# A change to a kernel

A Trainium2 kernel in raw Bass. Each change is traced through the code before it is run; then its result is given, and at the end why.

## The kernel

This version passes the check below. Parts that the changes do not touch are left out, as marked.

~~~python
from contextlib import ExitStack
import concourse.bass as bass
from concourse import mybir
P = 128
ALU = mybir.AluOpType
ACT = mybir.ActivationFunctionType
AX = mybir.AxisListType
F32 = mybir.dt.float32
BF16 = mybir.dt.bfloat16
I32 = mybir.dt.int32
U32 = mybir.dt.uint32
class Steps:
    def __init__(self, eng, sem, base=0):
        self.eng, self.sem, self.base, self.n = eng, sem, base, 0
# ... lines 15 to 23 left out
class Lanes:
    def __init__(self, eng, sem, lanes, base=0):
        self.eng, self.sem, self.base, self.n = eng, sem, base, 0
        self.last = [0] * lanes
    def __call__(self, lane, operation, *operands):
        self.join(lane)
        operation(*operands).then_inc(self.sem, 1)
        self.n += 1
        self.last[lane] = self.n
    def join(self, lane):
        if self.last[lane]:
            self.eng.wait_ge(self.sem, self.base + self.last[lane])
def staggered(eng, count, depth, stages, turn=2):
    def edge(steps):
        for i in steps:
            for lag, body in stages:
                if 0 <= i - lag < count:
                    body(i - lag, (i - lag) // turn, (i - lag) % turn)
    edge(range(depth))
    with eng.Fori(depth // turn, count // turn) as j:
        for s in range(turn):
            for lag, body in stages:
                body(j * turn + (s - lag), j + (s - lag) // turn, (s - lag) % turn)
    edge(range(count, count + depth))
def wait(eng, sem, value):
    if not (isinstance(value, int) and value <= 0):
        eng.wait_ge(sem, value)
def over(ap, n):
    return ap.unsqueeze(2).to_broadcast([ap.shape[0], ap.shape[1], n])
def row_sums(nc, lanes, parts):
    tt = nc.vector.tensor_tensor
    each = list(enumerate(parts))
    for l, (acc, src, out) in each:
        lanes(l, tt, acc, src[:, :, 0:16], src[:, :, 16:32], ALU.add)
    for i in range(2, parts[0][1].shape[2] // 16):
        for l, (acc, src, out) in each:
            lanes(l, tt, acc, acc, src[:, :, 16 * i:16 * i + 16], ALU.add)
    for l, (acc, src, out) in each:
        lanes(l, tt, acc[:, :, 0:4], acc[:, :, 0:4], acc[:, :, 4:8], ALU.add)
    for l, (acc, src, out) in each:
        lanes(l, tt, acc[:, :, 8:12], acc[:, :, 8:12], acc[:, :, 12:16], ALU.add)
    for l, (acc, src, out) in each:
        lanes(l, tt, acc[:, :, 0:4], acc[:, :, 0:4], acc[:, :, 8:12], ALU.add)
    for l, (acc, src, out) in each:
        lanes(l, tt, acc[:, :, 4:6], acc[:, :, 0:4:2], acc[:, :, 1:4:2], ALU.add)
    for l, (acc, src, out) in each:
        lanes(l, tt, out, acc[:, :, 4], acc[:, :, 5], ALU.add)
    for l, _ in each:
        lanes.join(l)
def square_sums(nc, lanes, parts):
    tt = nc.vector.tensor_tensor
# ... lines 75 to 86 left out
    for l, _, _, _ in each:
        lanes.join(l)
def exact_root(nc, step, a, y, w):
    tt, ts, stt = nc.vector.tensor_tensor, nc.vector.tensor_scalar, nc.vector.scalar_tensor_tensor
# ... lines 91 to 111 left out
    sb = lambda name, shape, dt=F32: ctx.enter_context(nc.sbuf_tensor(name, shape, dt))
    sem = lambda name: nc.alloc_semaphore(name=name)
# ... lines 114 to 122 left out
    ident = sb("ln_ident", [P, P])
# ... lines 124 to 129 left out
    chain = sem("ln_chain")
# ... lines 131 to 184 left out
        def _(pool):
            set_identity(nc, pool, ident, id0, id_ok)
            pool.wait_ge(centred, TG)
            nc.gpsimd.tensor_tensor(sq[:, 0:TG], c[:, 0:TG, :], c[:, 0:TG, :], ALU.mult).then_inc(sq_ok, 1)
            for t in range(T):
                pool.wait_ge(hi_ok, t + 1)
                nc.gpsimd.tensor_tensor(lo[:, t % 4, :], q0[:, t % 4, :], hi[:, t % 4, :],
                                        ALU.subtract).then_inc(lo_ok, 1)
        @block.tensor
        def _(pe):
            pe.wait_ge(id_ok, 1)
            pe.wait_ge(mask_ok, 1)
            nc.tensor.transpose(pk[0:T, 0:P], st[:, MASK, :], ident[:]).then_inc(turned, 1)
# ... lines 198 to 255 left out
    sb = lambda name, shape, dt=F32: ctx.enter_context(nc.sbuf_tensor(name, shape, dt))
    ps = lambda name, shape, dt=F32: ctx.enter_context(nc.psum_tensor(name, shape, dt))
    sem = lambda name: nc.alloc_semaphore(name=name)
    K = C // P
    CH = 512
    TT = CH // P
    NCH = T // CH
    D = C // HEADS
    E = w["Wr"].shape[1]
# ... lines 265 to 267 left out
    ident = sb("b_ident", [P, P])
# ... lines 269 to 281 left out
    top = sb("b_top", [1, B, 8])
    idx = sb("b_idx", [1, B, 8], U32)
    xc = sb("b_xc", [P, 2, TT, C])
    xT = sb("b_xT", [P, 2, K, CH])
# ... lines 286 to 292 left out
    pT = ps("b_pT", [P, K, CH])
    pq = ps("b_pq", [P, 2, CH])
    pv = ps("b_pv", [P, 2, 2, C])
    pg = ps("b_pg", [1, B, E])
    w_in = sem("b_w_in")
# ... lines 298 to 303 left out
    chain = sem("b_chain")
# ... lines 305 to 310 left out
    pq_ok = sem("b_pq_ok")
    pv_ok = sem("b_pv_ok")
# ... lines 313 to 324 left out
    N = B * NCH
# ... lines 326 to 377 left out
        def _(pool):
            nc.gpsimd.memset(ident[:], 0.0).then_inc(ident_a, 1)
            pool.wait_ge(ident_a, 1)
            nc.gpsimd.affine_select(out=ident[:], in_=ident[:], compare_op=ALU.not_equal, fill=1.0, base=0,
                                    pattern=[[-1, P]], channel_multiplier=1).then_inc(ident_ok, 1)
            nc.gpsimd.memset(va[:], 0.0).then_inc(ident_a, 1)
            pool.wait_ge(ident_a, 2)
            nc.gpsimd.memset(va[:, :, :, D:D + 1], 1.0).then_inc(va_set, 1)
            def load(n, u, s):
                wait(pool, t_ok, n - 1)
                pool.dma_start(xc[:, s], xn_t[:, tiles_of(u, s), :]).then_inc(xc_in[s], 16)
            staggered(pool, N, 2, [(0, load)])
# ... lines 390 to 522 left out
def attention(nc, qs_dram, ks_dram, vs_dram, kbias_dram, mask_dram, att_dram, B, T, C, HEADS, HV, ctx):
    sb = lambda name, shape, dt=F32: ctx.enter_context(nc.sbuf_tensor(name, shape, dt))
    ps = lambda name, shape, dt=F32: ctx.enter_context(nc.psum_tensor(name, shape, dt))
    sem = lambda name: nc.alloc_semaphore(name=name)
# ... lines 527 to 531 left out
    KT = T // P
# ... lines 533 to 542 left out
    groups = []
# ... lines 544 to 550 left out
    NG, N1 = len(groups), len(first)
    last = [max(g for g in range(NG) if groups[g][0] == qb) for qb in range(NB)]
# ... lines 553 to 584 left out
    prob = sb("c_prob", [P, 2, HQ, QB])
# ... lines 586 to 597 left out
    att = sb("c_att", [P, NQ, KT, HQ * D])
# ... lines 599 to 601 left out
    pm = ps("c_pm", [P, QB])
# ... lines 603 to 616 left out
    take_ok = sem("c_take_ok")
    turn_ok = sem("c_turn_ok")
    att_ok = sem("c_att_ok")
    chain = sem("c_chain")
# ... lines 621 to 631 left out
    with nc.Block() as block:
        @block.sync
        def _(sp):
            def load(m, s):
                for hh in range(HQ):
                    h = m * HQ + hh
                    sp.dma_start(qa[0:6 * D, s, hh, :], qs_dram[bass.ds(h * (6 * D), 6 * D)]).then_inc(qk_in[hh], 16)
                    sp.dma_start(ka[0:6 * D, s, hh, :], ks_dram[bass.ds(h * (6 * D), 6 * D)]).then_inc(qk_in[hh], 16)
                    sp.dma_start(ka[6 * D:6 * D + 1, s, hh, :],
                                 kbias_dram[bass.ds(m * HQ + hh, 1)]).then_inc(qk_in[hh], 16)
                sp.dma_start(vh[:, s], vs_dram[bass.ds(m, 1)][0]).then_inc(v_in[s], 16)
# ... lines 643 to 750 left out
        def _(act):
            def body(n, s, steps, turn):
                for kind, g, hh in steps:
                    if kind != "score":
                        continue
                    u = g * HQ + hh
                    w = sum(p[2] for p in groups[g][1])
                    act.wait_ge(score_ok, n * (NG * HQ) + (u + 1))
                    if hh == 0:
                        act.wait_ge(values_ok, n * NG + max(g - 1, 0))
                    nc.scalar.activation(prob[:, g % 2, hh, 0:w], pst[:, u % NS, 0:w], ACT.Exp).then_inc(exp_ok, 1)
            quads(act, body)
        @block.vector
        def _(dve):
# ... lines 765 to 771 left out
            def run(n, m, s, steps):
                for kind, a, hh in steps:
# ... lines 774 to 791 left out
                    elif kind == "take":
                        dve.wait_ge(values_ok, n * NG + (last[a] + 1))
                        dve.wait_ge(turn_ok, n * NB + a)
                        nc.vector.tensor_copy(osb[:], po[:]).then_inc(take_ok, 1)
                    elif kind == "turn":
                        dve.wait_ge(turn_ok, n * NB + (a + 1))
# ... lines 798 to 802 left out
                        step(tt(rec[:], rec[:], over(qm, HQ), ALU.mult))
                        dst = att[:, bass.ds(n, 1)] if not isinstance(n, int) else att[:, n:n + 1]
                        dst = dst[:, 0, a * 4:a * 4 + 4, :].rearrange("p t (h d) -> p t h d", d=D)
                        tt(dst, o[:, :, :, 0:D], rec[:].unsqueeze(3).to_broadcast([P, 4, HQ, D]),
# ... lines 807 to 813 stand in the diff
    K, TT = C // P, 4
    CH = TT * P
    NCH = T // CH
    NQ = 4
# ... lines 818 to 837 stand in the diff
    var_ok = [sem(f"d_var_ok{i}") for i in range(2)]
# ... lines 839 to 880 stand in the diff
                def body(n, u, s):
                    act.wait_ge(var_ok[i], n + 1)
                    nc.scalar.activation(rt[:, i, s], va[:, i, s], ACT.Sqrt).then_inc(root_ok[i], 1)
# ... lines 884 to 902 stand in the diff
            tt, ts = nc.vector.tensor_tensor, nc.vector.tensor_scalar
            def steps(i, n, per_chunk):
                return Steps(dve, chain[i], n * per_chunk)
            def statistics(step, src, i, s, eps):
                for t in range(TT):
                    ins = nc.vector.bn_stats(stats[:, i, t, :], src[:, t, :])
                step(ins)
                me, qe, mo, qo = (stats[:, i, :, j] for j in (1, 2, 4, 5))
# ... lines 911 to 918 left out
            def normalise(step, src, dst, i, s, n):
                root, one = rc[:, i, s], rt[:, i, s]
# ... lines 921 to 924 left out
                step(tt(root, root, one, ALU.add))
                step(ts(root, root, 0.5, None, ALU.mult))
                step(nc.vector.reciprocal(nq[:, i, s], root))
                for t in range(TT):
                    ins = ts(dst[:, t, :], src[:, t, :], mv[:, i, s, t, 0:1], nq[:, i, s, t:t + 1], ALU.subtract, ALU.mult)
# ... lines 930 to 937 stand in the diff
                dve.wait_ge(o_ok, n + 1)
                statistics(step, o[:, s], 0, s, 1e-8)
            def normed_attention(n, u, s):
                normalise(steps(1, n, 5), o[:, s], o[:, s], 0, s, n).then_inc(normed, 1)
                dve.wait_ge(normed, n + 1)
                tt(o[:, s], o[:, s], G[:].unsqueeze(1).to_broadcast([P, TT, C]), ALU.mult).then_inc(gm_ok, 1)
            def sum_up(n, u, s):
                dve.wait_ge(nb_ok, n + 1)
# ... lines 946 to 1116 stand in the diff
    sem = lambda name: nc.alloc_semaphore(name=name)
    BM = QL.shape[1]
    H8 = P // D
    hm = sb("l_hm", [P, H8])
    ones2 = sb("l_ones2", [P, P])
    ident = sb("l_ident", [P, P])
# ... lines 1123 to 1129 left out
    chain, chain_p = sem("l_chain"), sem("l_chain_p")
    hm_ok, q_ok, s2_ok, d_ok, e_ok = (sem(f"l_{n}") for n in ("hm_ok", "q_ok", "s2_ok", "d_ok", "e_ok"))
    k2_ok, cs_ok, bd_ok, t_ok, cm_ok, kt_ok = (sem(f"l_{n}") for n in ("k2_ok", "cs_ok", "bd_ok", "t_ok", "cm_ok", "kt_ok"))
    id0, id_ok = sem("l_id0"), sem("l_id_ok")
    tt, ts = nc.vector.tensor_tensor, nc.vector.tensor_scalar
# ... lines 1135 to 1170 left out
        def _(act):
            act.wait_ge(d_ok, 1)
            nc.scalar.activation(e2[:], d2[:], ACT.Exp).then_inc(e_ok, 1)
            act.wait_ge(t_ok, 1)
            nc.scalar.copy(KTb[:], pt[:]).then_inc(kt_ok, 1)
            act.wait_ge(kt_ok, 1)
# ... lines 1177 to 1203 left out
def kernel3(nc, qbd, KT, V1, tbd, B, T, M, NPR, ctx):
    sb = lambda name, shape, dt=F32: ctx.enter_context(nc.sbuf_tensor(name, shape, dt))
    ps = lambda name, shape, dt=F32: ctx.enter_context(nc.psum_tensor(name, shape, dt))
    sem = lambda name: nc.alloc_semaphore(name=name)
    NT = T // P
    HT = T // 2
    BM = NPR // 4
    ident = sb("t_ident", [P, P])
# ... lines 1212 to 1232 left out
    DEPTH = 4
    with nc.Block() as block:
# ... lines 1235 to 1305 left out
        def _(dve):
# ... lines 1307 to 1320 left out
            def divide(n, bm, r):
# ... lines 1322 to 1325 left out
                nc.vector.reciprocal(rs[:, s:s + 1], rs[:, s:s + 1]).then_inc(rs_ok, 1)
                wait(dve, rs_ok, n * 2 + 2)
                wait(dve, w_ok, n + 1)
                nc.vector.tensor_scalar(tsc[:], pw[:, 0:32], rs[:, s:s + 1], None, ALU.mult).then_inc(ts_ok, 1)
                wait(dve, ts_ok, n + 1)
                dst = tbd[:, bass.ds(n, 1), :][:, 0]
# ... lines 1332 to 1338 stand in the diff
    NG = NPR // 4
    At, X = (sb(f"i_{n}", [P, NPR, P]) for n in ("At", "X"))
# ... lines 1341 to 1348 stand in the diff
    id0, id_ok, eye_ok, mm_ok, dv_ok, ac_ok, w_ok = (
        sem(f"i_{n}") for n in ("id0", "id_ok", "eye_ok", "mm_ok", "dv_ok", "ac_ok", "w_ok"))
# ... lines 1351 to 1356 stand in the diff
                sp.dma_start(comb_dram[:, i * n * P:(i + 1) * n * P].rearrange("e (t q) -> t e q", q=P), cT[:, i, :]).then_inc(comb_out, 16)
            sp.wait_ge(comb_out, 16 * NTR)
        @block.gpsimd
        def _(pool):
            set_identity(nc, pool, eye, id0, id_ok)
            pool.wait_ge(id_ok, 1)
            for i, v in enumerate((7.0, 15.0, 13.0)):
                nc.gpsimd.tensor_scalar(eyes[:, i, :], eye[:], v, None, ALU.mult).then_inc(eye_ok, 1)
        @block.tensor
        def _(pe):
            with pe.Fori(0, ITERS) as it:
                plan = ((KTb, Vb), (Vb, KTb), (At, X), (At, X), (VTb, B3), (B3, VTb))
                for i, (lhs, rhs) in enumerate(plan):
                    for g in range(NG):
# ... lines 1371 to 1375 left out
                        else:
                            pe.wait_ge(dv_ok, it * (3 * NG) + ((dv - 1) * NG + g + 1))
                            pe.wait_ge(ac_ok, it * (3 * NG) + ((ac - 1) * NG + g + 1))
                        if i == 5:
                            pe.wait_ge(dv_ok, it * (3 * NG) + (2 * NG + g + 1))
# ... lines 1381 to 1384 left out
                        mm.then_inc(mm_ok, 1)
            pe.wait_ge(ac_ok, ITERS * 3 * NG)
            pe.wait_ge(dv_ok, ITERS * 3 * NG)
            for n in range(NPR):
# ... lines 1389 to 1394 stand in the diff
            mm.then_inc(turned, 1)
        @block.scalar
        def _(act):
            with act.Fori(0, ITERS) as it:
                for i, dst, scale in ((1, At, 1.0), (4, Vb, 0.25), (5, VTb, 0.25)):
                    for g in range(NG):
                        act.wait_ge(mm_ok, it * (6 * NG) + (i * NG + g + 1))
                        nc.scalar.activation(dst[:, g * 4:g * 4 + 4, :], pm[:, (i % 2) * NG + g], ACT.Copy,
                                             scale=scale).then_inc(ac_ok, 1)
            act.wait_ge(w_ok, 1)
            nc.scalar.copy(W[:].rearrange("p n e -> p (n e)"), pm[:, 0].rearrange("p a b -> p (a b)")).then_inc(ac_ok, 1)
            act.wait_ge(ac_ok, ITERS * 3 * NG + 1)
# ... lines 1407 to 1419 stand in the diff
    sb = lambda name, shape, dt=F32: ctx.enter_context(nc.sbuf_tensor(name, shape, dt))
    ps = lambda name, shape, dt=F32: ctx.enter_context(nc.psum_tensor(name, shape, dt))
    sem = lambda name: nc.alloc_semaphore(name=name)
    assert B == 2
    K = C // P
    H8, H = P // D, C // D
    NT = T // P
    N, DEPTH = B * NT, 8
    hm = sb("k_hm", [P, H8])
    kbd = sb("k_kbd", [P, B * K, H8, M])
    ident = sb("k_ident", [P, P])
# ... lines 1431 to 1438 left out
    x1 = sb("k_x1", [P, 2, C])
# ... lines 1440 to 1442 left out
    pv = ps("k_pv", [P, K, P])
    po = ps("k_po", [P, 512])
    id0, id_ok, hm_ok, w_in, kbd_ok, chain_p, max_ok, sum_ok = (
        sem(f"k_{n}") for n in ("id0", "id_ok", "hm_ok", "w_in", "kbd_ok", "chain_p", "max_ok", "sum_ok"))
    q_ok, s_ok, d_ok, e_ok, r_ok, n_ok, t_ok, ta_ok, v_ok, va_ok, o_ok, x2_ok = (
        sem(f"k_{n}") for n in ("q_ok", "s_ok", "d_ok", "e_ok", "r_ok", "n_ok", "t_ok", "ta_ok", "v_ok", "va_ok", "o_ok", "x2_ok"))
# ... lines 1449 to 1456 left out
            def load(n, u, s):
                wait(sp, x2_ok, n - 1)
                sp.dma_start(x1[:, s], at(x1_dram, n, u, s)).then_inc(x_in[s], 16)
            def store(n, u, s):
                wait(sp, x2_ok, n + 1)
                sp.dma_start(at(x2_dram, n, u, s), x2[:, s]).then_inc(x_out[s], 16)
# ... lines 1463 to 1555 left out
    sb = lambda name, shape: ctx.enter_context(nc.sbuf_tensor(name, shape, F32))
    g, u = (sb(n, [P, C // P, E + NSH, I]) for n in ("x_g", "x_u"))
    d = sb("x_d", [P, E + NSH, C])
    w_in = nc.alloc_semaphore(name="x_w_in")
    def load(eng):
        for e0, n, gs, us, ds in ((0, E, gw, uw, dw), (E, NSH, sgw, suw, sdw)):
            eng.dma_start(g[:, :, e0:e0 + n, :], gs.rearrange("(k p) e i -> p k e i", p=P)).then_inc(w_in, 16)
            eng.dma_start(u[:, :, e0:e0 + n, :], us.rearrange("(k p) e i -> p k e i", p=P)).then_inc(w_in, 16)
            eng.dma_start(d[:, e0:e0 + n, :], ds).then_inc(w_in, 16)
    return g, u, d, w_in, load
def experts(nc, xT, g, u, d, w_in, comb_dram, x2_dram, out_dram, N, C, I, E, NSH, ctx):
    sb = lambda name, shape, dt=F32: ctx.enter_context(nc.sbuf_tensor(name, shape, dt))
    ps = lambda name, shape, dt=F32: ctx.enter_context(nc.psum_tensor(name, shape, dt))
    sem = lambda name: nc.alloc_semaphore(name=name)
    K, CH, TT = C // P, 512, 4
    NCH = N // CH
# ... lines 1572 to 1578 left out
    py = ps("x_py", [P, 2, TT, C])
# ... lines 1580 to 1589 left out
        def _(sp):
            def body(s, c, t):
                sp.wait_ge(o_ok, c * 2)
                sp.dma_start(cb[:, s], comb_dram[:, bass.ds(c * CH, CH)].unsqueeze(0).to_broadcast([P, E, CH])).then_inc(cb_in[s], 16)
                sp.dma_start(x2[:, s], tiled(x2_dram)[:, bass.ds(c * TT, TT), :]).then_inc(cb_in[s], 16)
            chunks(sp, body)
        @block.gpsimd
        def _(pool):
            def body(s, c, t):
                pool.wait_ge(cb_in[s], t * 32 + 32)
                for e in range(E):
                    pool.wait_ge(s_ok, c * EA + (e + 1))
                    nc.gpsimd.tensor_tensor(sg[:, e % 2], sg[:, e % 2], cb[:, s, e], ALU.mult).then_inc(m_ok, 1)
            chunks(pool, body)
# ... lines 1604 to 1660 left out
def two_layers(nc, x, Wq, bq, Wk, bk, Wv, bv, gamma, beta, Wr, br, W1, b1, W2, b2, w_qkv, w_proj, router_wT, e_bias,
               gate_w, up_w, down_w, sh_gate_w, sh_up_w, sh_down_w, out):
    B, T, C = x.shape
    N = B * T
    HEADS, HV = 16, 32
    DA = C // HEADS
    NQ = B * HEADS // 4
    NPR = B * HEADS // 2
    M, ITERS = 64, 6
    E, GROUPS, TOP_GROUPS, TOP_K, SCALE = 16, 4, 2, 4, 2.5
    I = gate_w.shape[2]
    NSH = sh_gate_w.shape[1]
    flat = lambda a: a.rearrange("b t c -> (b t) c")
    dram = lambda name, shape, dt=F32: nc.dram_tensor(name, shape, dt).ap()
    xn = dram("s_xn", [N, C])
# ... lines 1676 to 1680 left out
    ffn = dram("s_ffn", [N, C])
    att = dram("s_att", [P, NQ, T // P, 4 * DA])
    x1 = dram("s_x1", [N, C])
    x2 = dram("s_x2", [N, C])
    comb_rows = dram("s_comb", [E, N])
    w = dict(Wq=Wq, Wk=Wk, Wv=Wv, bq=bq, bk=bk, bv=bv, Wr=Wr, br=br, W1=W1, b1=b1, W2=W2, b2=b2)
    rows = lambda a: a.rearrange("c s t -> (c s) t")
    with nc.cleanup_on_exit():
        with ExitStack() as c:
            norm_exact(nc, flat(x), xn, mask, kbias, B, N // P, C, c)
        with ExitStack() as c:
            project_and_ffn(nc, xn, w, qs, ks, vs, ffn, B, T, C, HEADS, HV, c)
        with ExitStack() as c:
            attention(nc, rows(qs), rows(ks), vs, kbias, mask, att, B, T, C, HEADS, HV, c)
# ... lines 1695 to 1702 stand in the diff
                KS = sb("KS", [P, B * C // P, M])
                W = sb("W", [P, NPR, 32])
                with ExitStack() as k23:
                    s2 = lambda name, shape: k23.enter_context(nc.sbuf_tensor(name, shape, F32))
                    comb = s2("comb", [P, N // P, E])
                    tbd = s2("tbd", [P, NPR, 32])
                    k2T, inv, invT = (s2(n, [P, NPR, P]) for n in ("k2T", "inv", "invT"))
                    with ExitStack() as kv:
                        s3 = lambda name, shape: kv.enter_context(nc.sbuf_tensor(name, shape, F32))
                        KT = s3("KT", [P, B * C // P, T])
                        V1 = s3("V1", [P, B, NPR // B, T // P, 32])
# ... lines 1714 to 1728 stand in the diff
                    kernel1(nc, QT, KS, W, w_proj, x1, x2, load, B, T, C, M, DA, c)
                with ExitStack() as c:
                    experts(nc, xT, g, u, d, w_in, comb_rows, x2, flat(out), N, C, I, E, NSH, c)
_INS = ['L0_attn_x', 'L0_attn_Wq', 'L0_attn_bq', 'L0_attn_Wk', 'L0_attn_bk', 'L0_attn_Wv', 'L0_attn_bv',
# ... lines 1733 to 1735 left out
def kernel(**inputs):
# ... lines 1737 to 1741 left out
    C = a['L0_attn_x'].shape[2]
# ... lines 1743 to 1751 left out
    for name in _INS:
        v = _np.ascontiguousarray(a[name])
        arrays[f"in_{name}_dram"] = v
        args.append(nc.dram_tensor(f"in_{name}_dram", v.shape, _mybir.dt.from_np(v.dtype), kind="ExternalInput").ap())
    shape = a['L0_attn_x'].shape
    args.append(nc.dram_tensor("out_0_dram", shape, _mybir.dt.float32, kind="ExternalOutput").ap())
# ... lines 1758 to 1760 left out
~~~

## The check

Each version is built for the chip and then run in the instruction-level simulator with its race detector on. The run must end, and the outputs must be finite and agree with the reference within bounds. A version can fail by a data race, a semaphore race, a deadlock, NaN or inf, wrong values, a read of memory that it has not written, or a refusal by the build. The simulator fills memory that was never written with NaN and refuses most reads of bytes that still belong to an earlier tile.

## Change 1, to the kernel above

~~~diff
--- before.py
+++ after.py
@@ -807,7 +807,8 @@
                            ALU.mult).then_inc(att_ok, 1)
             run(None, 0, 0, prologue)
             quads(dve, lambda n, s, steps, turn: run(n, beside(n, steps), s, steps))
-def join(nc, x_dram, xn_dram, att_dram, ffn_dram, gamma, beta, x1_dram, xT, B, T, C, ctx):
+def join_and_project(nc, x_dram, xn_dram, att_dram, ffn_dram, gamma, beta, x1_dram, wqkv, router_w, xT, QT, KT, V1,
+                     QL, KL, prob, spare, B, T, C, M, ctx):
     sb = lambda name, shape, dt=F32: ctx.enter_context(nc.sbuf_tensor(name, shape, dt))
     ps = lambda name, shape, dt=F32: ctx.enter_context(nc.psum_tensor(name, shape, dt))
     sem = lambda name: nc.alloc_semaphore(name=name)
@@ -818,20 +819,30 @@
     G = sb("d_gamma", [P, C])
     Bt = sb("d_beta", [P, C])
     ident = sb("d_ident", [P, P])
-    x = sb("d_x", [P, 2, TT, C])
+    chunk_view = lambda t: t[:].rearrange("p a b -> p (a b)").rearrange("p (s t c) -> p s t c", s=2, t=TT)
+    x, ff, x1, y1 = (chunk_view(t) for t in spare)
     xn = sb("d_xn", [P, 2, TT, C])
     at = sb("d_at", [P, 2, NQ, TT, C // NQ])
-    ff = sb("d_ff", [P, 2, TT, C])
     o = sb("d_o", [P, 2, TT, C])
-    xf = sb("d_xf", [P, 2, TT, C])
-    nb = sb("d_nb", [P, 2, TT, C])
-    x1 = sb("d_x1", [P, 2, TT, C])
-    y1 = sb("d_y1", [P, 2, TT, C])
     stats = sb("d_stats", [P, 2, TT, 6])
     mv = sb("d_mv", [P, 2, 2, TT, 2])
     va, rt, rc, nq = (sb(f"d_{n}", [P, 2, 2, TT]) for n in ("va", "rt", "rc", "nq"))
-    pT = ps("d_pT", [P, 2, K, CH])
+    NR, E = prob.shape[1], prob.shape[2]
+    NP = C // 32
+    L = T // M
+    w = sb("e_w", [P, K, 3 * C])
+    rw = sb("e_rw", [P, K, E])
+    xs = sb("e_xs", [P, K, CH])
+    pT = ps("d_pT", [P, K, CH])
+    pq = ps("e_pq", [P, 2, CH])
+    pv = ps("e_pv", [P, 2, 2, C])
+    pl = ps("e_pl", [P, NR, E])
+    wp_in, xs_ok, xT_ok = sem("e_w_in"), sem("e_xs_ok"), sem("e_xT_ok")
+    l_ok, prob_ok = sem("e_logits"), sem("e_prob")
+    pq_ok, pv_ok = sem("e_pq_ok"), sem("e_pv_ok")
+    q_ok, k_ok, v_ok, ls_ok = sem("e_q_ok"), sem("e_k_ok"), sem("e_v_ok"), sem("e_ls_ok")
     w_in, id0, id_ok = sem("d_w_in"), sem("d_id0"), sem("d_id_ok")
+    rest_in = [sem(f"d_rest_in{i}") for i in range(2)]
     in_ok = [sem(f"d_in{i}") for i in range(2)]
     chain = [sem(f"d_chain{i}") for i in range(4)]
     o_ok, normed = sem("d_o_ok"), sem("d_normed")
@@ -839,42 +850,42 @@
     root_ok = [sem(f"d_root_ok{i}") for i in range(2)]
     xf_ok, gm_ok, nb_ok = sem("d_xf_ok"), sem("d_gm_ok"), sem("d_nb_ok")
     x1_ok, y1_ok = sem("d_x1_ok"), sem("d_y1_ok")
-    turn_ok, take_ok = sem("d_turn_ok"), sem("d_take_ok")
+    turn_ok = sem("d_turn_ok")
     x1_out = [sem(f"d_x1_out{i}") for i in range(2)]
-    N, DEPTH = B * NCH, 4
+    N, DEPTH = B * NCH, 6
     place = lambda a, u, s: a.rearrange("(n p) c -> p n c", p=P)[:, bass.ds((u + s * NCH) * TT, TT), :]
     with nc.Block() as block:
         @block.sync
         def _(sp):
             sp.dma_start(G[:], gamma.unsqueeze(0).to_broadcast([P, C])).then_inc(w_in, 16)
             sp.dma_start(Bt[:], beta.unsqueeze(0).to_broadcast([P, C])).then_inc(w_in, 16)
-            def load(n, u, s):
-                wait(sp, xf_ok, n - 1)
+            sp.dma_start(w[:], wqkv.rearrange("(k p) n -> p k n", p=P)).then_inc(wp_in, 16)
+            sp.dma_start(rw[:], router_w.rearrange("(k p) e -> p k e", p=P)).then_inc(wp_in, 16)
+            def load_attention(n, u, s):
                 wait(sp, o_ok, n - 1)
-                for dst, src in ((x, x_dram), (xn, xn_dram), (ff, ffn_dram)):
-                    sp.dma_start(dst[:, s], place(src, u, s)).then_inc(in_ok[s], 16)
+                sp.dma_start(xn[:, s], place(xn_dram, u, s)).then_inc(in_ok[s], 16)
                 for q in range(NQ):
                     sp.dma_start(at[:, s, q], att_dram[:, s * NQ + q, bass.ds(u * TT, TT), :]).then_inc(in_ok[s], 16)
-            def store(n, u, s):
-                sp.wait_ge(x1_ok, n + 1)
-                sp.dma_start(place(x1_dram, u, s), x1[:, s]).then_inc(x1_out[s], 16)
-            staggered(sp, N, DEPTH, [(0, load), (2, store)])
-            for s in range(2):
-                sp.wait_ge(x1_out[s], 16 * N // 2)
+            def load_rest(n, u, s):
+                wait(sp, x1_ok, n - 1)
+                sp.dma_start(x[:, s], place(x_dram, u, s)).then_inc(rest_in[s], 16)
+                sp.dma_start(ff[:, s], place(ffn_dram, u, s)).then_inc(rest_in[s], 16)
+            staggered(sp, N, DEPTH, [(0, load_attention), (1, load_rest)])
         @block.gpsimd
         def _(pool):
             set_identity(nc, pool, ident, id0, id_ok)
             pool.wait_ge(w_in, 32)
             def add_experts(n, u, s):
-                pool.wait_ge(in_ok[s], u * 112 + 112)
-                wait(pool, x1_ok, n - 1)
-                nc.gpsimd.tensor_tensor(xf[:, s], x[:, s], ff[:, s], ALU.add).then_inc(xf_ok, 1)
+                pool.wait_ge(rest_in[s], u * 32 + 32)
+                nc.gpsimd.tensor_tensor(x[:, s], x[:, s], ff[:, s], ALU.add).then_inc(xf_ok, 1)
             def add_beta(n, u, s):
                 pool.wait_ge(gm_ok, n + 1)
-                wait(pool, x1_ok, n - 1)
-                nc.gpsimd.tensor_tensor(nb[:, s], o[:, s], Bt[:].unsqueeze(1).to_broadcast([P, TT, C]),
+                nc.gpsimd.tensor_tensor(o[:, s], o[:, s], Bt[:].unsqueeze(1).to_broadcast([P, TT, C]),
                                         ALU.add).then_inc(nb_ok, 1)
-            staggered(pool, N, DEPTH, [(0, add_experts), (1, add_beta)])
+            def keep(n, u, s):
+                pool.wait_ge(xs_ok, n + 1)
+                nc.gpsimd.tensor_copy(xT[:, :, bass.ds((u + s * NCH) * CH, CH)], xs[:]).then_inc(xT_ok, 1)
+            staggered(pool, N, DEPTH, [(1, add_beta), (1, add_experts), (4, keep)])
         @block.scalar
         def _(act):
             def root(i):
@@ -884,19 +895,63 @@
                 return body
             def take(n, u, s):
                 act.wait_ge(turn_ok, n + 1)
-                nc.scalar.copy(xT[:, :, bass.ds((u + s * NCH) * CH, CH)], pT[:, s]).then_inc(take_ok, 1)
-            staggered(act, N, DEPTH, [(0, root(0)), (2, root(1)), (3, take)])
+                wait(act, l_ok, n)
+                wait(act, xT_ok, n)
+                nc.scalar.copy(xs[:], pT[:]).then_inc(xs_ok, 1)
+            def take_products(n, u, s):
+                for i in range(2):
+                    act.wait_ge(pq_ok, n * 4 + (i + 1))
+                    nc.scalar.activation(QT[:, s * K + i, bass.ds(u * CH, CH)], pq[:, i, :], ACT.Copy,
+                                         scale=0.25).then_inc(q_ok, 1)
+                for i in range(2):
+                    act.wait_ge(pv_ok, n * 2 + (i + 1))
+                    dst = V1[:, s, :, bass.ds(u * TT + 2 * i, 2), :].rearrange("p q t e -> p t q e")
+                    nc.scalar.copy(dst, pv[:, i].rearrange("p t (q e) -> p t q e", q=NP)).then_inc(v_ok, 1)
+            def store(n, u, s):
+                act.wait_ge(x1_ok, n + 1)
+                act.dma_start(place(x1_dram, u, s), x1[:, s]).then_inc(x1_out[s], 16)
+            staggered(act, N, DEPTH, [(0, root(0)), (2, root(1)), (2, store), (4, take_products), (3, take)])
+            for s in range(2):
+                act.wait_ge(x1_out[s], 16 * N // 2)
+            act.wait_ge(l_ok, N)
+            nc.scalar.activation(prob[:], pl[:], ACT.Sigmoid).then_inc(prob_ok, 1)
         @block.tensor
         def _(pe):
             pe.wait_ge(id_ok, 1)
             def turn(n, u, s):
                 pe.wait_ge(y1_ok, n + 1)
-                wait(pe, take_ok, n - 1)
+                wait(pe, xs_ok, n)
                 for k in range(K):
                     for t in range(TT):
-                        mm = nc.tensor.transpose(pT[:, s, k, t * P:(t + 1) * P], y1[:, s, t, k * P:(k + 1) * P], ident[:])
+                        mm = nc.tensor.transpose(pT[:, k, t * P:(t + 1) * P], y1[:, s, t, k * P:(k + 1) * P], ident[:])
                 mm.then_inc(turn_ok, 1)
-            staggered(pe, N, DEPTH, [(3, turn)])
+            def products(n, u, s):
+                pe.wait_ge(xs_ok, n + 1)
+                for i in range(4):
+                    if i < 2:
+                        wait(pe, k_ok, n * 2 + (i - 1))
+                        wait(pe, ls_ok, n * 4 + (i - 1))
+                    else:
+                        pe.wait_ge(q_ok, n * 2 + (i - 1))
+                    for k in range(K):
+                        mm = nc.tensor.matmul(pq[:, i % 2, :], w[:, k, i * P:(i + 1) * P], xs[:, k, :],
+                                              start=(k == 0), stop=(k == K - 1))
+                    mm.then_inc(pq_ok, 1)
+                for t in range(TT):
+                    if t % 2 == 0:
+                        wait(pe, v_ok, n * 2 + (t // 2 - 1))
+                    for k in range(K):
+                        mm = nc.tensor.matmul(pv[:, t // 2, t % 2, :], xs[:, k, t * P:(t + 1) * P], w[:, k, 2 * C:],
+                                              start=(k == 0), stop=(k == K - 1))
+                    if t % 2 == 1:
+                        mm.then_inc(pv_ok, 1)
+                for t in range(TT):
+                    for k in range(K):
+                        mm = nc.tensor.matmul(pl[:, bass.ds((u + s * NCH) * TT + t, 1), :][:, 0], xs[:, k, t * P:(t + 1) * P],
+                                              rw[:, k, :], start=(k == 0), stop=(k == K - 1))
+                mm.then_inc(l_ok, 1)
+            pe.wait_ge(wp_in, 32)
+            staggered(pe, N, DEPTH, [(3, turn), (4, products)])
         @block.vector
         def _(dve):
             dve.wait_ge(w_in, 32)
@@ -930,8 +985,8 @@
                 return ins
             def attended(n, u, s):
                 step = steps(0, n, 3)
-                dve.wait_ge(in_ok[s], u * 112 + 112)
-                wait(dve, nb_ok, n - 1)
+                dve.wait_ge(in_ok[s], u * 80 + 80)
+                wait(dve, x1_ok, n - 1)
                 ins = tt(o[:, s].rearrange("p t (q e) -> p q t e", q=NQ), at[:, s],
                          xn[:, s].rearrange("p t (q e) -> p q t e", q=NQ), ALU.add)
                 ins.then_inc(o_ok, 1)
@@ -946,171 +1001,25 @@
                 dve.wait_ge(xf_ok, n + 1)
                 wait(dve, x1_out[s], u * 16)
                 wait(dve, y1_ok, n - 1)
-                tt(x1[:, s], nb[:, s], xf[:, s], ALU.add).then_inc(x1_ok, 1)
+                tt(x1[:, s], o[:, s], x[:, s], ALU.add).then_inc(x1_ok, 1)
                 dve.wait_ge(x1_ok, n + 1)
                 statistics(steps(2, n, 3), x1[:, s], 1, s, 1e-5)
             def second_norm(n, u, s):
                 wait(dve, turn_ok, n - 1)
                 normalise(steps(3, n, 5), x1[:, s], y1[:, s], 1, s, n).then_inc(y1_ok, 1)
-            staggered(dve, N, DEPTH, [(2, sum_up), (0, attended), (1, normed_attention), (3, second_norm)])
-def project(nc, wqkv, xT, QT, KT, V1, QL, KL, router_w, e_bias, comb, GR, TOPG, TOPK, SCALE, B, T, C, M, ctx):
-    sb = lambda name, shape, dt=F32: ctx.enter_context(nc.sbuf_tensor(name, shape, dt))
-    ps = lambda name, shape, dt=F32: ctx.enter_context(nc.psum_tensor(name, shape, dt))
-    sem = lambda name: nc.alloc_semaphore(name=name)
-    K, TT, CH = C // P, 4, 512
-    NCH = T // CH
-    NR, E = comb.shape[1], comb.shape[2]
-    EG = E // GR
-    NP = C // 32
-    L = T // M
-    w = sb("e_w", [P, K, 3 * C])
-    xs = sb("e_xs", [P, 2, K, CH])
-    pq = ps("e_pq", [P, 4, CH])
-    pv = ps("e_pv", [P, 2, 2, C])
-    rw = sb("e_rw", [P, K, E])
-    pl = ps("e_pl", [P, NR, E])
-    w_in, xs_ok = sem("e_w_in"), sem("e_xs_ok")
-    eb = sb("r_eb", [P, E])
-    prob, sc = (sb(f"r_{n}", [P, NR, E]) for n in ("prob", "sc"))
-    rank, tmp = (sb(f"r_{n}", [P, 2, NR, E]) for n in ("rank", "tmp"))
-    gs = sb("r_gs", [P, NR, GR])
-    s1 = sb("r_s1", [P, NR])
-    chain = sem("r_chain")
-    r_in, l_done, p_done = sem("e_r_in"), sem("e_logits"), sem("e_prob")
-    pq_ok, pv_ok = sem("e_pq_ok"), sem("e_pv_ok")
-    q_ok, k_ok, v_ok, l_ok = sem("e_q_ok"), sem("e_k_ok"), sem("e_v_ok"), sem("e_l_ok")
-    N = B * NCH
-    with nc.Block() as block:
-        @block.sync
-        def _(sp):
-            sp.dma_start(rw[:], router_w.rearrange("(k p) e -> p k e", p=P)).then_inc(r_in, 16)
-            sp.dma_start(eb[:], e_bias.unsqueeze(0).to_broadcast([P, E])).then_inc(r_in, 16)
-            sp.dma_start(w[:], wqkv.rearrange("(k p) n -> p k n", p=P)).then_inc(w_in, 16)
-        @block.gpsimd
-        def _(pool):
-            def copy(n, u, s):
-                wait(pool, pv_ok, n * 2 - 2)
-                nc.gpsimd.tensor_copy(xs[:, s], xT[:, :, bass.ds(u * CH + s * T, CH)]).then_inc(xs_ok, 1)
-            staggered(pool, N, 2, [(0, copy)])
-        @block.tensor
-        def _(pe):
-            pe.wait_ge(r_in, 32)
-            for t in range(NR):
-                for k in range(K):
-                    mm = nc.tensor.matmul(pl[:, t, :], xT[:, k, t * P:(t + 1) * P], rw[:, k, :], start=(k == 0), stop=(k == K - 1))
-            mm.then_inc(l_done, 1)
-            pe.wait_ge(w_in, 16)
-            def products(n, u, s):
-                for i in range(4):
-                    wait(pe, (q_ok, k_ok)[i // 2], n * 2 + (i % 2 - 1))
-                    wait(pe, l_ok, n * 4 + (i - 3))
-                    for k in range(K):
-                        mm = nc.tensor.matmul(pq[:, i, :], w[:, k, i * P:(i + 1) * P], xT[:, k, bass.ds(u * CH + s * T, CH)],
-                                              start=(k == 0), stop=(k == K - 1))
-                    mm.then_inc(pq_ok, 1)
-                wait(pe, xs_ok, n + 1)
-                for t in range(TT):
-                    if t % 2 == 0:
-                        wait(pe, v_ok, n * 2 + (t // 2 - 1))
-                    for k in range(K):
-                        mm = nc.tensor.matmul(pv[:, t // 2, t % 2, :], xs[:, s, k, t * P:(t + 1) * P], w[:, k, 2 * C:],
-                                              start=(k == 0), stop=(k == K - 1))
-                    if t % 2 == 1:
-                        mm.then_inc(pv_ok, 1)
-            staggered(pe, N, 2, [(0, products)])
-        @block.scalar
-        def _(act):
-            def take(n, u, s):
-                for i in range(2):
-                    act.wait_ge(pq_ok, n * 4 + (i + 1))
-                    nc.scalar.activation(QT[:, s * K + i, bass.ds(u * CH, CH)], pq[:, i, :], ACT.Copy,
-                                         scale=0.25).then_inc(q_ok, 1)
-                for i in range(2):
-                    act.wait_ge(pv_ok, n * 2 + (i + 1))
-                    dst = V1[:, s, :, bass.ds(u * TT + 2 * i, 2), :].rearrange("p q t e -> p t q e")
-                    nc.scalar.copy(dst, pv[:, i].rearrange("p t (q e) -> p t q e", q=NP)).then_inc(v_ok, 1)
-            act.wait_ge(l_done, 1)
-            nc.scalar.activation(prob[:], pl[:], ACT.Sigmoid).then_inc(p_done, 1)
-            staggered(act, N, 2, [(0, take)])
-        @block.vector
-        def _(dve):
-            def take(n, u, s):
+            def take_products(n, u, s):
                 for i in range(4):
                     if i < 2:
                         dve.wait_ge(q_ok, n * 2 + (i + 1))
                         src = QT[:, s * K + i, bass.ds(u * CH, CH)]
                     else:
                         dve.wait_ge(pq_ok, n * 4 + (i + 1))
-                        nc.vector.tensor_copy(KT[:, s * K + i - 2, bass.ds(u * CH, CH)], pq[:, i, :]).then_inc(k_ok, 1)
-                        src = pq[:, i, :]
+                        src = pq[:, i % 2, :]
+                        nc.vector.tensor_copy(KT[:, s * K + i - 2, bass.ds(u * CH, CH)], src).then_inc(k_ok, 1)
                     dst = (QL, KL)[i // 2][:, s * K + i % 2, bass.ds(u * (CH // L), CH // L)]
                     nc.vector.tensor_reduce(dst, src.rearrange("p (l n) -> p l n", n=L), AX.X,
-                                            ALU.add).then_inc(l_ok, 1)
-            lanes = Lanes(dve, chain, 2)
-            tt, ts = nc.vector.tensor_tensor, nc.vector.tensor_scalar
-            groups = sc[:].rearrange("p t (g i) -> p t g i", i=EG)
-            def both(operation, *operands):
-                lanes.join(1)
-                lanes(0, operation, *operands)
-                lanes.last[1] = lanes.last[0]
-            def group_scores():
-                dve.wait_ge(r_in, 32)
-                dve.wait_ge(p_done, 1)
-                both(tt, sc[:], prob[:], eb[:].unsqueeze(1).to_broadcast([P, NR, E]), ALU.add)
-                pairs = [(i, j) for i in range(EG) for j in range(i + 1, EG)]
-                best = [tmp[:, l, :, 0:GR] for l in range(2)]
-                for n, (i, j) in enumerate(pairs):
-                    l = n % 2
-                    sum_ = tmp[:, l, :, GR:2 * GR] if n >= 2 else best[l]
-                    lanes(l, tt, sum_, groups[:, :, :, i], groups[:, :, :, j], ALU.add)
-                    if n >= 2:
-                        lanes(l, tt, best[l], best[l], sum_, ALU.max)
-                both(tt, gs[:], best[0], best[1], ALU.max)
-            def start_ranks(n):
-                for l in range(2):
-                    lanes(l, nc.vector.memset, rank[:, l, :, 0:n], 0.0)
-            def count(val, n, items):
-                for i0 in items:
-                    for after in (True, False):
-                        part = []
-                        for l, i in enumerate((i0, i0 + 1)):
-                            cols = slice(i + 1, n) if after else slice(0, i)
-                            if cols.stop > cols.start:
-                                part.append((l, i, cols))
-                        for l, i, cols in part:
-                            me = val[:, :, i:i + 1].to_broadcast([P, NR, cols.stop - cols.start])
-                            lanes(l, tt, tmp[:, l, :, cols], me, val[:, :, cols], ALU.is_ge if after else ALU.is_gt)
-                        for l, i, cols in part:
-                            lanes(l, tt, rank[:, l, :, cols], rank[:, l, :, cols], tmp[:, l, :, cols], ALU.add)
-            def chosen(n, top):
-                both(tt, rank[:, 0, :, 0:n], rank[:, 0, :, 0:n], rank[:, 1, :, 0:n], ALU.add)
-                both(ts, rank[:, 0, :, 0:n], rank[:, 0, :, 0:n], float(top), None, ALU.is_lt)
-            def choose_groups():
-                start_ranks(GR)
-                count(gs[:], GR, range(0, GR, 2))
-                chosen(GR, TOPG)
-                both(tt, groups, groups, rank[:, 0, :, 0:GR].unsqueeze(3).to_broadcast([P, NR, GR, EG]), ALU.mult)
-                start_ranks(E)
-            def weights():
-                chosen(E, TOPK)
-                both(tt, prob[:], prob[:], rank[:, 0], ALU.mult)
-                both(nc.vector.tensor_reduce, s1[:], prob[:], AX.X, ALU.add)
-                both(ts, s1[:], s1[:], 1e-20, None, ALU.add)
-                both(nc.vector.reciprocal, s1[:], s1[:])
-                both(ts, s1[:], s1[:], SCALE, None, ALU.mult)
-                both(tt, comb[:], prob[:], over(s1[:], E), ALU.mult)
-                lanes.join(0)
-            PER = -(-(E // 2) // (N - 3))
-            for n in range(N):
-                take(n, n // 2, n % 2)
-                if n == 0:
-                    group_scores()
-                elif n == 1:
-                    choose_groups()
-                elif n < N - 1:
-                    count(sc[:], E, range((n - 2) * PER * 2, min(E, (n - 1) * PER * 2), 2))
-                else:
-                    weights()
+                                            ALU.add).then_inc(ls_ok, 1)
+            staggered(dve, N, DEPTH, [(2, sum_up), (0, attended), (1, normed_attention), (3, second_norm), (4, take_products)])
 def landmarks(nc, QL, KL, qbd, KS, kb, KTb, Vb, VTb, M, D, NPR, ctx):
     sb = lambda name, shape, dt=F32: ctx.enter_context(nc.sbuf_tensor(name, shape, dt))
     ps = lambda name, shape, dt=F32: ctx.enter_context(nc.psum_tensor(name, shape, dt))
@@ -1332,7 +1241,7 @@
                 nc.vector.tensor_tensor(dst.rearrange("p (h d) -> p h d", h=2), tsc[:].rearrange("p (h d) -> p h d", h=2),
                                         over(bmask[:], 16), ALU.mult).then_inc(o_ok, 1)
             staggered(dve, NPR, DEPTH, [(1, maximum), (3, divide), (2, take_values)], 4)
-def inverse(nc, KTb, Vb, VTb, tbd, W, comb, comb_dram, NPR, ITERS, ctx):
+def inverse(nc, KTb, Vb, VTb, tbd, W, e_bias, comb, comb_dram, GR, TOPG, TOPK, SCALE, NPR, ITERS, ctx):
     sb = lambda name, shape, dt=F32: ctx.enter_context(nc.sbuf_tensor(name, shape, dt))
     ps = lambda name, shape, dt=F32: ctx.enter_context(nc.psum_tensor(name, shape, dt))
     sem = lambda name: nc.alloc_semaphore(name=name)
@@ -1341,8 +1250,15 @@
     B3 = sb("i_B3", [P, NPR, P])
     eye = sb("i_eye", [P, P])
     eyes = sb("i_eyes", [P, 3, P])
-    NT, E = comb.shape[1], comb.shape[2]
-    NTR = NT * E // P
+    NR, E = comb.shape[1], comb.shape[2]
+    EG = E // GR
+    eb = sb("r_eb", [P, E])
+    sc = sb("r_sc", [P, NR, E])
+    rank, tmp = (sb(f"r_{n}", [P, 2, NR, E]) for n in ("rank", "tmp"))
+    gs = sb("r_gs", [P, NR, GR])
+    s1 = sb("r_s1", [P, NR])
+    chain, r_in, routed = sem("r_chain"), sem("r_in"), sem("r_routed")
+    NTR = NR * E // P
     cT = sb("i_cT", [P, NTR, P])
     turned, ct_ok, comb_out = (sem(f"i_{n}") for n in ("turned", "ct_ok", "comb_out"))
     pm = ps("i_pm", [P, 2 * NG, 4, P])
@@ -1351,6 +1267,7 @@
     with nc.Block() as block:
         @block.sync
         def _(sp):
+            sp.dma_start(eb[:], e_bias.unsqueeze(0).to_broadcast([P, E])).then_inc(r_in, 16)
             sp.wait_ge(ct_ok, 1)
             n = P // E
             for i in range(NTR):
@@ -1389,6 +1306,7 @@
                 mm = nc.tensor.matmul(pm[:, 0].rearrange("p a b -> p (a b)")[:, n * 32:(n + 1) * 32], VTb[:, n, :],
                                       tbd[:, n, :], start=True, stop=True)
             mm.then_inc(w_ok, 1)
+            pe.wait_ge(routed, 1)
             n = P // E
             for i in range(NTR):
                 mm = nc.tensor.transpose(pm[:, 1, i, :], comb[:, i * n:(i + 1) * n, :].rearrange("p t e -> p (t e)"), eye[:])
@@ -1407,13 +1325,78 @@
         @block.vector
         def _(dve):
             dve.wait_ge(eye_ok, 3)
-            with dve.Fori(0, ITERS) as it:
-                for i, dst, e in ((0, X, 0), (2, X, 1), (3, B3, 2)):
-                    for g in range(NG):
-                        dve.wait_ge(mm_ok, it * (6 * NG) + (i * NG + g + 1))
-                        nc.vector.scalar_tensor_tensor(dst[:, g * 4:g * 4 + 4, :], pm[:, (i % 2) * NG + g], -1.0,
-                                                       eyes[:, e:e + 1, :].to_broadcast([P, 4, P]), ALU.mult,
-                                                       ALU.add).then_inc(dv_ok, 1)
+            lanes = Lanes(dve, chain, 2)
+            tt, ts = nc.vector.tensor_tensor, nc.vector.tensor_scalar
+            groups = sc[:].rearrange("p t (g i) -> p t g i", i=EG)
+            def both(operation, *operands):
+                lanes.join(1)
+                lanes(0, operation, *operands)
+                lanes.last[1] = lanes.last[0]
+            def group_scores():
+                dve.wait_ge(r_in, 16)
+                both(tt, sc[:], comb[:], eb[:].unsqueeze(1).to_broadcast([P, NR, E]), ALU.add)
+                pairs = [(i, j) for i in range(EG) for j in range(i + 1, EG)]
+                best = [tmp[:, l, :, 0:GR] for l in range(2)]
+                for n, (i, j) in enumerate(pairs):
+                    l = n % 2
+                    sum_ = tmp[:, l, :, GR:2 * GR] if n >= 2 else best[l]
+                    lanes(l, tt, sum_, groups[:, :, :, i], groups[:, :, :, j], ALU.add)
+                    if n >= 2:
+                        lanes(l, tt, best[l], best[l], sum_, ALU.max)
+                both(tt, gs[:], best[0], best[1], ALU.max)
+            def start_ranks(n):
+                for l in range(2):
+                    lanes(l, nc.vector.memset, rank[:, l, :, 0:n], 0.0)
+            def count(val, n, items):
+                for i0 in items:
+                    for after in (True, False):
+                        part = []
+                        for l, i in enumerate((i0, i0 + 1)):
+                            cols = slice(i + 1, n) if after else slice(0, i)
+                            if cols.stop > cols.start:
+                                part.append((l, i, cols))
+                        for l, i, cols in part:
+                            me = val[:, :, i:i + 1].to_broadcast([P, NR, cols.stop - cols.start])
+                            lanes(l, tt, tmp[:, l, :, cols], me, val[:, :, cols], ALU.is_ge if after else ALU.is_gt)
+                        for l, i, cols in part:
+                            lanes(l, tt, rank[:, l, :, cols], rank[:, l, :, cols], tmp[:, l, :, cols], ALU.add)
+            def chosen(n, top):
+                both(tt, rank[:, 0, :, 0:n], rank[:, 0, :, 0:n], rank[:, 1, :, 0:n], ALU.add)
+                both(ts, rank[:, 0, :, 0:n], rank[:, 0, :, 0:n], float(top), None, ALU.is_lt)
+            def choose_groups():
+                start_ranks(GR)
+                count(gs[:], GR, range(0, GR, 2))
+                chosen(GR, TOPG)
+                both(tt, groups, groups, rank[:, 0, :, 0:GR].unsqueeze(3).to_broadcast([P, NR, GR, EG]), ALU.mult)
+                start_ranks(E)
+            def weights():
+                chosen(E, TOPK)
+                both(tt, comb[:], comb[:], rank[:, 0], ALU.mult)
+                both(nc.vector.tensor_reduce, s1[:], comb[:], AX.X, ALU.add)
+                both(ts, s1[:], s1[:], 1e-20, None, ALU.add)
+                both(nc.vector.reciprocal, s1[:], s1[:])
+                both(ts, s1[:], s1[:], SCALE, None, ALU.mult)
+                both(tt, comb[:], comb[:], over(s1[:], E), ALU.mult)
+                lanes.join(0)
+            def polynomial(it, i, dst, e):
+                for g in range(NG):
+                    dve.wait_ge(mm_ok, it * (6 * NG) + (i * NG + g + 1))
+                    nc.vector.scalar_tensor_tensor(dst[:, g * 4:g * 4 + 4, :], pm[:, (i % 2) * NG + g], -1.0,
+                                                   eyes[:, e:e + 1, :].to_broadcast([P, 4, P]), ALU.mult,
+                                                   ALU.add).then_inc(dv_ok, 1)
+            for it in range(ITERS):
+                for j, (i, dst, e) in enumerate(((0, X, 0), (2, X, 1), (3, B3, 2))):
+                    polynomial(it, i, dst, e)
+                    part = it * 3 + j
+                    if part == 0:
+                        group_scores()
+                    elif part == 1:
+                        choose_groups()
+                    elif part < 2 + E // 2:
+                        count(sc[:], E, [2 * (part - 2)])
+                    elif part == 2 + E // 2:
+                        weights()
+            dve.sem_inc(routed, 1)
             dve.wait_ge(turned, 1)
             nc.vector.tensor_copy(cT[:], pm[:, 1, 0:NTR, :]).then_inc(ct_ok, 1)
 def kernel1(nc, QT, KS, W, wproj, x1_dram, x2_dram, load_ahead, B, T, C, M, D, ctx):
@@ -1695,8 +1678,6 @@
     with nc.cleanup_on_exit():
         with ExitStack() as layer:
             xT = layer.enter_context(nc.sbuf_tensor("xT", [P, C // P, N], F32))
-            with ExitStack() as c:
-                join(nc, flat(x), xn, att, ffn, gamma, beta, x1, xT, B, T, C, c)
             with ExitStack() as lm:
                 sb = lambda name, shape: lm.enter_context(nc.sbuf_tensor(name, shape, F32))
                 QT = sb("QT", [P, B * C // P, T])
@@ -1714,15 +1695,15 @@
                         QL, KL = (s3(n, [P, B * C // P, M]) for n in ("QL", "KL"))
                         qbd = s3("qbd", [P, NPR, P])
                         with ExitStack() as c:
-                            project(nc, w_qkv, xT, QT, KT, V1, QL, KL, router_wT, e_bias, comb,
-                                    GROUPS, TOP_GROUPS, TOP_K, SCALE, B, T, C, M, c)
+                            join_and_project(nc, flat(x), xn, att, ffn, gamma, beta, x1, w_qkv, router_wT, xT, QT, KT, V1,
+                                             QL, KL, comb, (k2T, inv, invT, qbd), B, T, C, M, c)
                         with ExitStack() as c:
                             k2 = c.enter_context(nc.sbuf_tensor("k2", [P, NPR, P], F32))
                             landmarks(nc, QL, KL, qbd, KS, k2, k2T, inv, invT, M, DA, NPR, c)
                         with ExitStack() as c:
                             kernel3(nc, qbd, KT, V1[:].rearrange("p b q t e -> p (b q) t e"), tbd, B, T, M, NPR, c)
                     with ExitStack() as c:
-                        inverse(nc, k2T, inv, invT, tbd, W, comb, comb_rows, NPR, ITERS, c)
+                        inverse(nc, k2T, inv, invT, tbd, W, e_bias, comb, comb_rows, GROUPS, TOP_GROUPS, TOP_K, SCALE, NPR, ITERS, c)
                 g, u, d, w_in, load = expert_weights(nc, gate_w, up_w, down_w, sh_gate_w, sh_up_w, sh_down_w,
                                                      C, I, E, NSH, lm)
                 with ExitStack() as c:
~~~

### Trace

1. Hunks in order.
- `join` becomes `join_and_project`. x, ff, x1 and y1 become views of k2T, inv, invT and qbd. xf and nb vanish. w, rw, xs, pq, pv, pl and new semaphores arrive. pT shrinks to [P,K,CH].
- DEPTH goes from 4 to 6. Sync loads split into `load_attention` (in_ok, 80 per chunk) and `load_rest` (rest_in, 32 per chunk).
- Pool works in place on x and o, and gains `keep` (xs to xT). ACT gains `take_products`, `store` and the final Sigmoid. PE gains `products`. DVE gains `take_products`.
- `project` is removed. Its routing moves into `inverse`, with python-unrolled DVE iterations, `routed` and `r_in`.
- The caller drops the early `join` and passes comb, spare and e_bias.

2. Sizes. HEADS=16, `assert B == 2` and `6 * D` partitions suggest C=256, so K=2, NPR=16 and NG=4. T is not printed. `pm[:, 1, i, :]` has 4 slots for NTR = 2T·16/16384, so T ≤ 2048. T=2048 gives N=8. Does depth 6 fit? `edge(range(6))`, Fori(3,4) for i=6,7, then `edge(range(8,14))`: each i once. With lag 4, s=0: u=j-2, s=0, n=2j-4, at least 2 in the loop, so every wait value there is positive. A T of 1024 would make N=4 and repeat steps; nothing printed fixes T, but the four-slot transposes, the depth and the squeezed buffers point to 2048.

3. SBUF bytes per partition at T=2048.
- Outer: xT, QT, KT, V1 at 32768 each = 131072; KS 1024; W, comb, tbd 6144; k2T, inv, invT 24576; QL, KL 2048; qbd 8192. Sum 173056.
- Inner: G, Bt, ident 2560; xn, at, o 24576; stats 192, mv 128, four small ones 256; w 6144; rw 128; xs 4096. Sum 38080.
- Total 211136. The Trainium skill's SBUF page gives 224 minus 16 KiB, about 208 KiB. About 1,700 bytes remain, so it fits narrowly.

4. PSUM: pT 4 KiB, pq 4, pv 4, pl 32·16·4 = 2 KiB: seven banks, pl inside one bank. Many groups with start=True share the pl bank; each finishes before the next begins. The skill's PSUM page says `first_mm` clears bits, not data, so earlier logits survive. The same holds for the two groups in each pv bank.

5. Views: `chunk_view` turns [P,16,128] into 2048 elements, as (2,4,256). Each of x, ff, x1, y1 is written before its first read, by DMA, DMA, sum_up and second_norm. Landmarks runs in a later Block, and ACT waits `x1_out` for 16·8//2 = 64 per slot before this one ends.

6. Loads. Could `load_attention(n)` overwrite data attended(n-2) still reads? `wait(sp, o_ok, n - 1)` covers it. `load_rest(n)` waits x1_ok n-1: sum_up(n-2) has read x, and it waited xf_ok, so ff has been read too. Five DMAs give 80 and two give 32; DVE and Pool wait for the full count, and the next pair on a slot is issued only after that use.

7. In-place o. normed_attention(n) increments gm_ok, add_beta rewrites o and increments nb_ok, sum_up reads o. attended(n+2) waits `x1_ok, n - 1` (with its own n), which is sum_up of the same slot done. In step i, sum_up(i-2) is emitted before attended(i), so the wait is met by an earlier DVE instruction. No race in o.

8. x1 and y1. sum_up(n) waits `x1_out[s], u*16` and y1_ok n-1: the store and second_norm of n-2 are finished. second_norm(n) waits turn_ok n-1 before rewriting y1. turn(n) waits y1_ok n+1 and xs_ok n, so pT is free.

9. xs has one buffer. take(n) waits l_ok ≥ n (all products of n-1, since `l_ok` is on the last matmul and matmuls complete in order) and xT_ok ≥ n (keep(n-1)). Both readers wait xs_ok n+1. Closed on both sides.

10. pq banks. In chunk n, i=0 waits k_ok ≥ 2n-1 and ls_ok ≥ 4n-1, the copy and the third reduce of the previous chunk, both from bank 0. i=1 waits 2n and 4n. i=2 waits q_ok ≥ 2n+1, ACT's read of bank 0; DVE takes i<2 from QT in SBUF, after q_ok. i=3 waits 2n+2. At n=2: 3/7, 4/8, 5, 6. At n=7: 13/27, 14/28, 15, 16. pv: t=0 waits v_ok 2n-1, t=2 waits 2n. All match.

11. Is there a cycle at step i? ACT runs root0(i), root1(i-2), store(i-2), take_products(i-4), take(i-3). The last needs products(i-4) and keep(i-4). PE runs turn(i-3), which needs second_norm(i-3) from DVE step i, then products(i-4), which needs take(i-4) from ACT step i-1 and q_ok from ACT step i. DVE needs root1(i-3) and root0(i-1), both ACT step i-1, before second_norm; only its last body, take_products(i-4), needs ACT step i. keep(i-4) sits behind add_beta(i-1), met by DVE normed_attention(i-1), and add_experts(i-1), met by load_rest(i-1), which needs only sum_up(i-3). Nothing points back. First trips skip nonpositive waits; at i=4 take(1) needs l_ok 1 and xT_ok 1, both produced in step 4. At i=11 products(7) drains with no turn ahead.

12. Operand legality. Pool touches x, ff, o, Bt, xs and xT, all SBUF. KT and QT are SBUF destinations from PSUM on DVE and ACT. The store on the ACT queue is HWDGE. The matmul output `pl[:, bass.ds(...), :][:, 0]` is new in the printed code; whether the builder handles it the Trainium skill does not say. The run is 64 bytes in one bank.

13. Routing in `inverse`. comb holds the sigmoid after `act.wait_ge(l_ok, N)`. Parts 0..17: scores at 0, groups at 1, counts 2..9 covering items 0..15, weights at 10. `both` joins both lanes before each in-place comb step. PE reads comb after `pe.wait_ge(routed, 1)`. Could the bare `dve.sem_inc(routed, 1)` fire early? The skill warns that sequencer increments do not wait for engine completion, but `lanes.join(0)` at the end of weights has already waited for the last comb write. Closed by that join. DVE's later arrival only delays dv_ok, whose waits are counted.

14. The mm_ok waits with python `it` carry the old numbers; PE and ACT keep Fori. pm bank 1 is free for the transposes after both total waits. Removed take_ok has no waiter left; prob_ok has none either.

15. Weighing: no fault found. The riskiest new access is the single xs buffer, closed by `wait(act, l_ok, n)` and `wait(act, xT_ok, n)`. Remaining doubt is the narrow SBUF margin, the unprinted T and the new PSUM output into `pl`. The forecast is a pass.

Verdict before the run: it passes the check (chance of passing: 80 in 100).

### Result

The version passed the check.

## Why change 1 passed

A near version deadlocked:

~~~text
DeadlockException: Deadlock detected!
simulate(): machine quiescent with 49 timeline(s) still parked — deadlock:
  core 0 I-12478: parked on SemWait { wait: SyncWait { sync_type: semaphore, id: 131, ant_name: Some("d_x1_ok"), wait_mode: sem_ge_imm, wait_value: Some(4), wait_reg: None }, receive_overhead_ns: 0 }
  core 0 I-12521: parked on SemWait { wait: SyncWait { sync_type: semaphore, id: 129, ant_name: Some("d_gm_ok"), wait_mode: sem_ge_imm, wait_value: Some(5), wait_reg: None }, receive_overhead_ns: 35 }
[cut]
~~~

From that version to this one:

~~~diff
--- before.py
+++ after.py
@@ -911,5 +911,5 @@
                 act.wait_ge(x1_ok, n + 1)
                 act.dma_start(place(x1_dram, u, s), x1[:, s]).then_inc(x1_out[s], 16)
-            staggered(act, N, DEPTH, [(0, root(0)), (2, root(1)), (2, store), (3, take), (4, take_products)])
+            staggered(act, N, DEPTH, [(0, root(0)), (2, root(1)), (2, store), (4, take_products), (3, take)])
             for s in range(2):
                 act.wait_ge(x1_out[s], 16 * N // 2)
~~~

The change gives ACT, PE and DVE a loop through one `xs` buffer and two `pq` banks. `take(n)` holds `wait(act, l_ok, n)`, so it needs every matmul of `products(n-1)`. Those include i = 2, which holds `pe.wait_ge(q_ok, n * 2 + (i - 1))`, and only ACT's `take_products` increments `q_ok`. In staggered step i, `take` handles chunk i-3 and `take_products` chunk i-4, the very chunk `take` waits for. This version lists `(4, take_products), (3, take)`, so ACT drains chunk i-4 before waiting on `l_ok`.

The near version lists `take` first. At step 4, `take(1)` waits for `l_ok` 1. `products(0)` stops at i = 2 waiting for `q_ok` 1, whose increment sits behind `take(1)` in ACT's program. DVE's `take_products(0)` waits for the same `q_ok`, after `normed_attention(3)` and `sum_up(2)`. So `d_gm_ok` stays at 4 and `d_x1_ok` at 3, which fits the parked waits for 5 and 4. Neither line names its engine. The wait for 5 must be `add_beta(4)`, since only `add_beta` waits on `gm_ok`; the wait for 4 fits `load_rest(5)`. Both lines show victims, not the cycle itself. The deciding rule comes from the code: a wait must not precede, in one engine's program, the increment it depends on.

The trace in hindsight. The forecast was right. Step 11 decided it: it gives ACT's order as `take_products(i-4)`, then `take(i-3)`, and notes that products(i-4) needs "q_ok from ACT step i". 

Step 2 rested on a guess for T. The near run's wait for `d_gm_ok` 5 needs N of at least 5, so T = 1024 (N = 4) is out, and 2048 fits the bound of step 2. The pass settles, for this checker, that the buffers fit in SBUF and that the output into `pl` is accepted; the figure of about 1,700 bytes still rests on T = 2048, and the chip was not run. Step 15 named the `xs` waits as the riskiest place, but gave less weight to the body order that keeps `l_ok` reachable.

To carry over. When a staggered pipeline puts a wait for a whole chunk of another engine's work beside the body that frees that work's PSUM banks, and that chunk cannot finish until that body has freed them, check their order in the stage list: the freeing body must come before the wait on the same engine.
